# A change to a kernel

A Trainium2 kernel in raw Bass. Each change is traced through the code before it is run; then its result is given, and at the end why.

## The inputs

From the reference program:

~~~python
kernel_name = 'mk_xattn_seq_d4_seqx_r8_3a2d96'
~~~

The reference program's inputs, by name, type and shape:

~~~text
x: float32 [8, 100, 128]
ctx_1024: float32 [8, 1444, 128]
mask_Bx1xSxS2_bf0: bool [8, 1, 100, 1444]
L0_xattn_wq: float32 [128, 128]
L0_xattn_wk: float32 [128, 128]
L0_xattn_wv: float32 [128, 128]
L0_xattn_wo: float32 [128, 128]
L0_xattn_bo: float32 [128]
L0_xattn_gq: float32 [128]
L0_xattn_gkv: float32 [128]
L1_xattn_Wq: float32 [128, 128]
L1_xattn_bq: float32 [128]
L1_xattn_Wk: float32 [128, 128]
L1_xattn_bk: float32 [128]
L1_xattn_Wv: float32 [128, 128]
L1_xattn_bv: float32 [128]
L1_xattn_Wo: float32 [128, 128]
L1_xattn_bo: float32 [128]
L1_xattn_gamma: float32 [128]
L1_xattn_beta: float32 [128]
L2_xattn_Wq: float32 [128, 128]
L2_xattn_bq: float32 [128]
L2_xattn_Wk: float32 [128, 128]
L2_xattn_bk: float32 [128]
L2_xattn_Wv: float32 [128, 128]
L2_xattn_bv: float32 [128]
L2_xattn_W1: float32 [512, 128]
L2_xattn_b1: float32 [512]
L2_xattn_W2: float32 [128, 512]
L2_xattn_b2: float32 [128]
L2_xattn_ln_g: float32 [128]
L2_xattn_ln_b: float32 [128]
L3_xattn_Wq: float32 [128, 128]
L3_xattn_bq: float32 [128]
L3_xattn_Wk: float32 [128, 128]
L3_xattn_bk: float32 [128]
L3_xattn_Wv: float32 [128, 128]
L3_xattn_bv: float32 [128]
L3_xattn_ln_gamma: float32 [128]
L3_xattn_ln_beta: float32 [128]
~~~

## The kernel

This version passes the check below. Parts that the changes do not touch are left out, as marked.

~~~python
from contextlib import ExitStack
import numpy as np
import concourse.bass as bass
from concourse import mybir
F32 = mybir.dt.float32
F16 = mybir.dt.float16
BF16 = mybir.dt.bfloat16
U8 = mybir.dt.uint8
I32 = mybir.dt.int32
ALU = mybir.AluOpType
ACT = mybir.ActivationFunctionType
AX = mybir.AxisListType.X
B, S, D = 8, 100, 128
KEYS = 1444
H, DH = 16, 8
T, HT = 4, 4
QW = HT * S
FF = 512
NCH = 12
# ... lines 20 to 22 left out
GROUPS = [range(0, 4), range(4, 8), range(8, 12)]
SCALE = float(DH) ** -0.5
# ... lines 25 to 31 stand in the diff
COLC = {n: i for i, n in enumerate(["gkv", "bk1", "bk2", "bk3", "bq2", "ffb0", "ffb1", "ffb2", "ffb3"])}
NG = [3, 3, 0, 3]
STEPS = [T * NCH, T * NCH, 0, T * NCH]
EPS = [1e-6, 1e-5, 1e-5, 1e-6]
# ... lines 36 to 48 stand in the diff
    def __init__(self, layer, batch, reg=None, parity=None):
        self.L, self.batch, self.reg = layer, batch, reg
        self.par = batch % 2 if parity is None else parity
    def rows_of(self, tile):
        if self.reg is None:
            return tile[:, self.batch, :]
        return tile[:, bass.ds(self.reg + self.batch if self.batch else self.reg, 1), :].rearrange("s a d -> s (a d)")
def build(nc, ctx_in, x_in, mask_in, w_qkv, w_o, w_1, w_2, rows_in, cols_in, bq_in, headmask_in, heads_in, ident_in, causal_in, out):
    with ExitStack() as es:
        def sb(name, shape, dt=F32):
            return es.enter_context(nc.sbuf_tensor(name, shape, dt))
        def psum(name, banks=1):
            return es.enter_context(nc.psum_tensor(name, [128, 512 * banks], F32))
# ... lines 62 to 64 left out
        wo = sb("wo", [128, 2, D])
        w1 = sb("w1", [128, FF])
        w2 = sb("w2", [128, FF // 128, D])
# ... lines 68 to 70 left out
        rows = sb("rows", [S, len(ROW), D])
        cols = sb("cols", [128, len(COLC)])
# ... lines 73 to 82 left out
        bq2 = sb("bq2", [128, 1])
# ... lines 84 to 87 left out
        maskflag = sb("maskflag", [1, 1], I32)
# ... lines 89 to 91 left out
        maskmax = sb("maskmax", [128, 2, NCH, S], BF16)
# ... lines 93 to 98 left out
        ct = sb("ct", [128, 2, 2, KEYS], F16)
        kf = sb("kf", [128, KEYS])
        kp = sb("kp", [128, 2, KEYS], F16)
        krep = sb("krep", [PARTS + 1, 2, T, KEYS], F16)
        vx = sb("vx", [128, 2, NCH * PAIRS, VW])
        xcur = sb("xcur", [S, D])
        xT = sb("xT", [128, 2, S], F16)
        qf = sb("qf", [PARTS, T, S])
        qs = sb("qs", [PARTS, T, S], F16)
        qmax = sb("qmax", [PARTS, 2, T, HT, S], F16)
        qexp = sb("qexp", [PARTS + 1, 2, T, HT, S], F16)
        mx = sb("mx", [128, T * QW], F16)
        mneg = sb("mneg", [S, H], F16)
        mrow = sb("mrow", [H, S], F16)
# ... lines 113 to 116 left out
        oT = sb("oT", [128, S])
# ... lines 118 to 125 left out
        cx2 = sb("cx2", [128, 2, S])
        k2 = sb("k2", [128, S])
        q2 = sb("q2", [128, S])
        v2 = sb("v2", [S, H, DH + 1])
        kbd2 = sb("kbd2", [128, H, S])
        sc2 = sb("sc2", [S, H, S])
        max2 = sb("max2", [S, H])
        pT2 = sb("pT2", [S, H, S])
        att2 = sb("att2", [S, D])
# ... lines 135 to 144 stand in the diff
            "ctx_loaded": [32, 32, 0, 32], "row_power": [1, 0, 0, 0], "ctx_normal": [1, 0, 0, 0],
            "ct_filled": G, "ct_read": G, "ct_lo": G, "k_filled": G, "k_read": G, "k_lo": G,
            "x_copied": one, "xT_filled": one, "x_hi": one, "x_lo": one, "q_filled": one, "q_read": one,
# ... lines 148 to 154 stand in the diff
            "oT_ready": no2, "wo_filled": no2, "wo_read": no2,
            "var_ready": [0, 1, 0, 1], "rstd_ready": [0, 1, 0, 1], "x_next": no2, "out_ready": [0, 0, 0, 1],
# ... lines 157 to 170 left out
        sem = {name: es.enter_context(nc.semaphore(name)) for name in list(PER) + setup_names}
        READ = {"xT": ("x_lo", 1), "q": ("q_read", 1), "mn": ("mrow_ready", 1), "O": ("o_read", 1),
# ... lines 173 to 183 left out
        def at(engine, name, u, k):
            per = PER[name][u.L]
            value = B * sum(PER[name][:u.L]) + per * u.batch + k
            if u.reg is None or not per:
                return sem[name], max(value, 0)
            if engine not in registers:
                registers[engine] = ([engine.alloc_register(f"count{i}") for i in range(4)], {})
            counts, products = registers[engine]
            if per > 1 and (per not in products or products[per][1] is not u.reg):
                product = products[per][0] if per in products else engine.alloc_register(f"times{per}")
                engine.reg_mul(product, u.reg, per)
                products[per] = (product, u.reg)
            term = products[per][0] if per > 1 else u.reg
            if value == 0:
                return sem[name], term
            counts.append(counts.pop(0))
            engine.reg_add(counts[-1], term, value)
            return sem[name], counts[-1]
# ... lines 202 to 210 left out
        def stage_of(n, units, reg=None, base=0):
            def unit(i):
                if not 0 <= i < len(units):
                    return None
                u = units[i]
                if reg is None:
                    return u
                return Unit(u.L, u.batch - units[base].batch, reg, u.par)
            return Stage(unit(n + 3), unit(n + 2), unit(n + 1), unit(n), unit(n - 1))
        def pipeline(engine, units, run, first=-3, last=None):
            n = first
            last = len(units) if last is None else last
# ... lines 223 to 228 stand in the diff
                        run(stage_of(n + 1, units, b, n), n)
                        leave_loop(n, units, b)
                    n += 4
# ... lines 232 to 247 stand in the diff
        block = es.enter_context(nc.Block())
        @block.sync
        def _(sp):
            for dst, src in ((ident[:, :], ident_in[0]), (xall[:, :, :], x_in.rearrange("b s d -> s b d")),
                             (rows[:, :, :], rows_in), (cols[:, :], cols_in),
                             (wk[:, :, :], w_qkv[:, :, T * PARTS:T * PARTS + D].rearrange("l c n -> c l n")),
                             (wq[:, :, :, :], w_qkv[:, :, 0:T * PARTS].rearrange("l c (t p) -> c l t p", t=T)),
                             (wv[:, :, :], w_qkv[:, :, T * PARTS + D:T * PARTS + 2 * D].rearrange("l c n -> c l n")),
# ... lines 256 to 259 left out
                sp.dma_start(dst, src).then_inc(sem["const_in"], 16)
# ... lines 261 to 270 left out
            def load(u):
                src = batch_of(ctx_in, u)
# ... lines 273 to 275 left out
                sp.dma_start(nat[0:full, :, :], src[0:full * NCH * D].rearrange("(p c d) -> p c d", c=NCH, d=D)).then_inc(sem["ctx_loaded"], 16)
                sp.dma_start(nat[full:full + 1, 0:LONG, :], src[full * NCH * D:KEYS * D].rearrange("(b c d) -> b c d", b=1, d=D)
                             ).then_inc(sem["ctx_loaded"], 16)
            def load2(u):
                src = batch_of(ctx_in, u)
# ... lines 281 to 284 left out
                sp.dma_start(nat2[:, :], src[0:S * D].rearrange("(s d) -> s d", d=D)).then_inc(sem["nat2_in"], 16)
            def replicate(u, g, before, steps):
                _, c0, n, _ = groups()[g]
# ... lines 288 to 292 left out
                for t in range(T):
                    for j, part in enumerate((0, 0, 1)):
                        sp.dma_start(krep[32 * j:32 * j + 32, u.par, t, c0:c0 + n],
                                     kp[32 * t:32 * t + 32, part, c0:c0 + n]).then_inc(sem[f"krep_in{g}"], 16)
            def exp_copies(u, before):
# ... lines 298 to 302 left out
                sp.dma_start(qexp[0:PARTS, u.par, :, :, :].rearrange("p t h s -> p (t h s)"),
                             qmax[:, u.par, :, :, :].rearrange("p t h s -> p (t h s)")).then_inc(sem["qexp_in"], 16)
# ... lines 305 to 311 left out
            def maximum_row(u):
                sp.wait_ge(*at(sp, "mrow_ready", u, 1))
                sp.dma_start(qexp[PARTS:PARTS + 1, u.par, :, :, :].rearrange("o t h s -> o (t h) s"), mrow[:, :]
                             ).then_inc(sem["mrow_in"], 16)
            def store(u):
                dst = batch_of(out, u)
# ... lines 318 to 321 left out
            def stage(s, n):
# ... lines 323 to 327 left out
                if s.prep is not None and s.prep.L == 1:
                    src = batch_of(mask_in, s.prep)
# ... lines 330 to 353 left out
        def _(pool):
            def low_part(u, g, src, dst, reads, done):
                _, c0, n, _ = groups()[g]
# ... lines 357 to 372 left out
            def spread(u, before):
                if before is not None:
                    pool.wait_ge(*at(pool, "smax_used", before, 0))
                    pool.wait_ge(*at(pool, "qexp_in", before, 0))
# ... lines 377 to 411 left out
            for i in range(2):
                pool.memset(vx[:, i, :, :], 0.0).then_inc(sem["pool_ready"], 1)
                pool.wait_ge(sem["pool_ready"], 2 + 2 * i)
                pool.memset(vx[:, i, :, 0:2 * (DH + 1)].rearrange("p a (f e) -> p a f e", f=2)[:, :, :, DH:DH + 1], 1.0
                            ).then_inc(sem["pool_ready"], 1)
                pool.wait_ge(sem["pool_ready"], 3 + 2 * i)
            pool.memset(v2[:, :, DH:DH + 1], 1.0).then_inc(sem["pool_ready"], 1)
            pool.wait_ge(sem["x_power"], 1)
            pool.tensor_tensor(rinv[0:S, 0:B], ssq[0:S, 0:B], half[0:S, 0:B], ALU.pow).then_inc(sem["x_root"], 1)
            pool.wait_ge(sem["vector_ready"], 1)
            pipeline(pool, UNITS, stage)
# ... lines 423 to 436 stand in the diff
                               at(pe, "ctx_loaded", u, PER["ctx_loaded"][u.L]))
                ps = begin(f"ct{g}", u)
                chunks, c0, _, r = groups()[g]
                for c in chunks:
                    to = chunk(c)[0] - c0
                    last = pe.transpose(ps[:, to:to + r], nat[0:r, c, :], ident[0:r, 0:r])
                last.then_inc(sem["ct_filled"], 1)
            def keys(u, g):
                pe.wait_ge(*at(pe, "ct_lo", u, g + 1))
                ps = begin(f"k{g}", u)
                _, c0, n, _ = groups()[g]
# ... lines 448 to 451 left out
            def vals(u, g):
                ps = begin(f"v{g}", u)
                for i, c in enumerate(groups()[g][0]):
                    c0, r = chunk(c)
# ... lines 456 to 471 left out
            def queries(u):
                pe.wait_ge(*at(pe, "x_lo", u, 1))
                ps = begin("q", u)
                for t in range(T):
                    for j, (w, p) in enumerate(((0, 0), (0, 1), (1, 0))):
                        last = pe.matmul(ps[0:PARTS, S * t:S * t + S], wq16[:, w, u.L, t, :], xT[:, p, :],
                                         start=(j == 0), stop=(j == 2))
                last.then_inc(sem["q_filled"], 1)
# ... lines 480 to 509 stand in the diff
                pe.wait_ge(*at(pe, "m_ready", u, 2))
                ps = begin("mn", u)
                pe.transpose(ps[0:H, :].bitcast(F16)[:, 0:S], mneg[:, :], ident16[0:S, 0:S]
                             ).then_inc(sem["mn_filled"], 1)
            def exp_scores(u, j, masks):
                c, t = divmod(j, T)
                c0, r = chunk(c)
# ... lines 517 to 521 left out
                pe.wait_ge(*at(pe, "probs_ready", u, j - SR + 1))
# ... lines 523 to 552 left out
            def project(u):
                pe.wait_ge(*at(pe, "oT_ready", u, 1))
                ps = begin("wo", u)
                pe.matmul(ps[0:S, 0:D], oT[:, :], wo[:, u.L, :], start=True, stop=True).then_inc(sem["wo_filled"], 1)
            def context_input2(u):
                pe.wait_ge(*at(pe, "nat2_in", u, 32))
                ps = begin("cx2", u)
# ... lines 560 to 565 stand in the diff
                    pe.matmul(ps[32 * t:32 * t + 32, S:2 * S], wq[:, 2, t, 0:32], cx2[:, 1, :], start=True, stop=True)
                pe.matmul(ps[0:S, 2 * S:2 * S + D], cx2[:, 0, :], wv[:, 2, :], start=True, stop=True
                          ).then_inc(sem["kqv2_filled"], 1)
            def scores2(u, t):
                if t == 0:
                    pe.wait_ge(*at(pe, "kbd2_ready", u, 1))
                ps = begin(f"s2{t}", u)
                pe.matmul(ps[0:S, 0:QW], q2[:, :], kbd2[:, HT * t:HT * t + HT, :].rearrange("p h s -> p (h s)"),
                          start=True, stop=True).then_inc(sem["s2_filled"], 1)
            def transposed2(u, t):
                if t == 0:
                    pe.wait_ge(*at(pe, "exp2_ready", u, 1))
                ps = begin(f"pt2{t}", u)
                for h in range(HT):
# ... lines 580 to 585 stand in the diff
                                     stop=True)
                last.then_inc(sem["o2_filled"], 1)
            def attention_back2(u):
                pe.wait_ge(*at(pe, "att2_ready", u, 1))
# ... lines 590 to 600 stand in the diff
                last.then_inc(sem["w2_filled"], 1)
            def layer2(s, j):
                if s.att2 is not None:
                    if j == AT2["cx"]:
                        context_input2(s.att2)
                    if j == AT2["kqv"]:
                        keys_queries_values2(s.att2)
# ... lines 608 to 614 left out
                if s.ff2 is not None:
# ... lines 616 to 619 left out
                    if j == AT2_FF["w2"]:
                        feed_forward2(s.ff2)
            def flag_sum():
                pe.wait_ge(sem["mask_counted"], 1)
                ps = begin("flag", None)
                pe.matmul(ps[0:1, 0:1], maskcount[:, :], ones[:, :], start=True, stop=True
                          ).then_inc(sem["flag_filled"], 1)
            def stage(s, n, masks=False):
# ... lines 628 to 634 stand in the diff
                        values(s.post, NSTEP - PVLAG + j)
                    for i in range(NSTEP):
                        if VALUES_AT[i] == j and s.exp is not None:
                            values(s.exp, i)
                    for g in range(3):
                        if s.prep is not None and j == AT[f"ct{g}"]:
# ... lines 641 to 659 left out
                    if s.top is not None and j == AT["mn"]:
                        maximum_rows(s.top)
                    layer2(s, j)
                    if n == FLAG_STAGE and j == NSTEP - 1:
                        flag_sum()
            pe.wait_ge(sem["pool_ready"], 6)
            pe.wait_ge(sem["const_ready"], 1)
# ... lines 667 to 679 stand in the diff
                _, c0, n, _ = groups()[g]
                act.wait_ge(*at(act, "ct_filled", u, g + 1))
                if g == 0:
# ... lines 683 to 691 stand in the diff
                if g == 0:
                    for i in range(3):
                        act.wait_ge(*at(act, f"krep_in{i}", u, 0))
                act.wait_ge(*at(act, "k_filled", u, g + 1))
# ... lines 696 to 711 stand in the diff
                act.copy(maskb[:, :], mask8[:, :]).then_inc(sem["mask_copied"], 1)
# ... lines 713 to 719 stand in the diff
                    act.wait_ge(*(at(act, "x_next", Unit(0, u.batch, u.reg, 0), 1) if u.L == 1 else
                                  at(act, "x2_next", Unit(2, u.batch, u.reg, 0), 1)))
                act.copy(xcur[:, :], u.rows_of(xall)
# ... lines 723 to 733 stand in the diff
                act.wait_ge(*at(act, "sexp_ready", u, j + 1))
                act.activation(probs[0:r, j % PR, :], sexp[j % SR][0:r, 0:QW], ACT.Exp).then_inc(sem["probs_ready"], 1)
            def accumulated(u):
                act.wait_ge(*at(act, "pv_done", u, STEPS[u.L]))
# ... lines 738 to 755 stand in the diff
                        act.activation(sc2[:, :, :], sc2[:, :, :], ACT.Exp).then_inc(sem["exp2_ready"], 1)
# ... lines 757 to 774 stand in the diff
                    if s.exp is not None:
                        exps(s.exp, j)
                    if s.post is not None and j == ACC_AT:
                        accumulated(s.post)
                    for g in range(3):
                        if s.prep is not None and j == AT[f"ct{g}"]:
# ... lines 781 to 796 left out
                    if n == FLAG_STAGE - 1 and j == AT["v2"] + 1:
# ... lines 798 to 800 left out
                    if s.top is not None and j == AT["mn"]:
# ... lines 802 to 808 stand in the diff
            pipeline(act, UNITS, stage)
        @block.vector
        def _(dve):
# ... lines 812 to 817 left out
            def power(u):
                dve.wait_ge(*at(dve, "ctx_loaded", u, 32))
                spans = ((0, 4, ROWS[0]), (4, NCH, ROWS[4]))
                for c0, c1, r in spans:
                    op = dve.tensor_tensor(sq[0:r, c0:c1, :], nat[0:r, c0:c1, :], nat[0:r, c0:c1, :], ALU.mult)
                own("own_power", u, op)
                for c0, c1, r in spans:
                    op = dve.tensor_reduce(ssq[0:r, c0:c1], sq[0:r, c0:c1, :], AX, ALU.add)
                own("own_power", u, op)
                for c0, c1, r in spans:
                    op = dve.tensor_scalar(ssq[0:r, c0:c1], ssq[0:r, c0:c1], 1.0 / D, EPS[0], ALU.mult, ALU.add)
# ... lines 829 to 838 stand in the diff
                dve.wait_ge(*at(dve, "q_spread", u, 0))
                own("own_q", u, dve.tensor_copy(qs[:, :, :], qf[:, :, :]))
# ... lines 841 to 851 stand in the diff
                    op = dve.tensor_tensor(dst, src, dst, ALU.max)
                op.then_inc(sem["smax_used"], 1)
            def maxima(u):
                n = chunk(0)[1]
# ... lines 856 to 862 stand in the diff
                k, own_name, done = (1, "own_2", "var2_ready") if u.L == 2 else (0, "own_ln", "var_ready")
                own(own_name, u, dve.tensor_reduce(mv[:, k, 0:1], src, AX, ALU.add))
                own(own_name, u, dve.scalar_tensor_tensor(out=xn[:, k, :], in0=mv[:, k, 0:1].broadcast_to([S, D]),
                                                          scalar=-1.0 / D, in1=src, op0=ALU.mult, op1=ALU.add))
                own(own_name, u, dve.tensor_tensor_reduce(squared[:, k, :], xn[:, k, :], xn[:, k, :], 1.0, 0.0, ALU.mult,
                                                          ALU.add, mv[:, k, 1:2]))
                dve.tensor_scalar(vare[:, k:k + 1], mv[:, k, 1:2], 1.0 / D, EPS[u.L], ALU.mult, ALU.add
                                  ).then_inc(sem[done], 1)
            def scale(u, dst, done):
                k, own_name, ready = (1, "own_2", "rstd2_ready") if u.L == 2 else (0, "own_ln", "rstd_ready")
                dve.wait_ge(*at(dve, ready, u, 1))
                own(own_name, u, dve.scalar_tensor_tensor(out=xn[:, k, :], in0=xn[:, k, :], scalar=rstd[:, k:k + 1],
                                                          in1=rows[:, ROW[f"g{u.L}"], :], op0=ALU.mult, op1=ALU.mult))
                dve.tensor_tensor(dst, xn[:, k, :], rows[:, ROW[f"b{u.L}"], :], ALU.add).then_inc(sem[done], 1)
            def residual(u):
# ... lines 878 to 884 stand in the diff
                    op = dve.reciprocal(sums[:, f], o[:, f, :, :, (DH + 1) * f + DH])
                own("own_o", u, op)
                for f in range(2):
                    op = dve.tensor_tensor(to[:, f], o[:, f, :, :, (DH + 1) * f:(DH + 1) * f + DH],
                                           sums[:, f].unsqueeze(3).broadcast_to([S, 2, 4, DH]), ALU.mult)
# ... lines 890 to 893 left out
                bv = rows[:, ROW[f"bv{u.L}"], :]
                if u.L == 1:
                    dve.tensor_tensor(oatt[:, 0, :], oatt[:, 0, :], bv, ALU.add).then_inc(sem["o_normal"], 1)
                    return
                own("own_o", u, dve.tensor_tensor(y[:, 0, :], oatt[:, 0, :], bv, ALU.add))
                own("own_o", u, dve.tensor_tensor(y[:, 0, :], y[:, 0, :], residual(u), ALU.add))
# ... lines 900 to 906 stand in the diff
                    dve.tensor_tensor(residual(u), y[:, 0, :], residual(u), ALU.add).then_inc(sem["x_next"], 1)
                    return
                own("own_y", u, dve.tensor_tensor(y[:, 0, :], y[:, 0, :], residual(u), ALU.add))
# ... lines 910 to 920 stand in the diff
                dve.wait_ge(*at(dve, "o2_read", u, 1))
                own("own_2", u, dve.tensor_tensor(y[:, 1, :], oatt[:, 1, :], rows[:, ROW["bv2"], :], ALU.add))
                own("own_2", u, dve.tensor_tensor(y[:, 1, :], y[:, 1, :], residual(u), ALU.add))
# ... lines 924 to 930 stand in the diff
            def layer2(s, j):
                if s.att2 is not None:
                    for t in range(T):
                        if j == AT2[f"s{t}"]:
                            causal2(s.att2, t)
                    if j == AT2["max"]:
                        dve.wait_ge(*at(dve, "s2_read", s.att2, T))
                        dve.tensor_reduce(max2[:, :], sc2[:, :, :], AX, ALU.max, negate=True).then_inc(sem["max2_ready"], 1)
                    if j == AT2["o"] + 1:
                        output2(s.att2)
                    if j == AT2["scale"]:
                        scale(s.att2, att2[:, :], "att2_ready")
                if s.ff2 is not None and j == AT2_FF["w2"] + 1:
                    feed_forward2(s.ff2)
# ... lines 945 to 951 stand in the diff
                        output(s.post)
                    if s.post is not None and s.post.L < 3 and j == AT["wo"] + 1:
                        projected(s.post)
                    if s.prep is not None and j == AT["xT"]:
                        inputs(s.prep)
                    if s.prep is not None and j == AT["q"]:
# ... lines 958 to 974 left out
            dve.memset(krep[PARTS:PARTS + 1, :, :, :], 1.0).then_inc(sem["const_ready"], 1)
# ... lines 976 to 981 left out
            dve.tensor_scalar(bq2[:, :], cols[:, COLC["bq2"]:COLC["bq2"] + 1], SCALE, None, ALU.mult)
# ... lines 983 to 999 left out
def kernel(**inputs):
# ... lines 1001 to 1011 left out
    rows = np.stack([a[row[n]] for n in ROW])
    b1 = a["L2_xattn_b1"].reshape(FF // 128, 128)
    cols = np.stack([a["L0_xattn_gkv"], a["L1_xattn_bk"], a["L2_xattn_bk"], a["L3_xattn_bk"], a["L2_xattn_bq"],
# ... lines 1015 to 1038 left out
~~~

## The check

Each version is built for the chip and then run in the instruction-level simulator with its race detector on. The run must end, and the outputs must be finite and agree with the reference within bounds. A version can fail by a data race, a semaphore race, a deadlock, NaN or inf, wrong values, a read of memory that it has not written, or a refusal by the build. The simulator fills memory that was never written with NaN and refuses most reads of bytes that still belong to an earlier tile.

## Change 1, to the kernel above

~~~diff
--- before.py
+++ after.py
@@ -25,7 +25,7 @@
 MASKED = [-30000.0, -1e30]
 VW = 32
 PAIRS = H // 2
-PR, SR = 6, 2
+PR, SR, MR = 6, 2, 3
 PARTS = 3 * 32
 ROW = {n: i for i, n in enumerate(
     ["gq", "bo0", "bv1", "bo1", "g1", "b1", "bv2", "g2", "b2", "ff2", "bv3", "g3", "b3"])}
@@ -36,13 +36,15 @@
 NSTEP = NCH * T
 AT = {"ct0": 0, "ct1": 2, "ct2": 4, "O": 5, "k0": 8, "OT": 9, "k1": 11, "wo": 12, "k2": 14, "xT": 16, "q": 18,
       "v0": 21, "v1": 23, "v2": 25, "mk0": 27, "mk1": 29, "mk2": 31, "mn": 43}
-AT2 = {"cx": 3, "kqv": 7, "s0": 13, "s1": 15, "s2": 17, "s3": 20, "max": 21, "exp": 28, "pt0": 30, "pt1": 32,
+AT2 = {"cx": 3, "kqv": 7, "s0": 13, "s1": 15, "s2": 17, "s3": 19, "max": 20, "exp": 28, "pt0": 30, "pt1": 32,
        "pt2": 34, "pt3": 36, "o": 38, "scale": 44}
 AT2_FF = {"at": 1, "h": 6, "w2": 10}
+BANK = {"ct0": 0, "ct1": 1, "ct2": 0, "O": 1, "k0": 0, "OT": 1, "k1": 0, "wo": 1, "k2": 0, "xT": 1, "q": 0, "v0": 1,
+        "v1": 0, "v2": 1, "mk0": 0, "mk1": 1, "mk2": 0, "mn": 1, "flag": 1, "at2": 1, "cx2": 0, "h2": 0, "kqv2": 1,
+        "w2": 0, "s20": 0, "s21": 1, "s22": 0, "s23": 1, "pt20": 0, "pt21": 1, "pt22": 0, "pt23": 1, "o2": 0}
 PVLAG = 3
 VALUES_AT = [5, 5, 6, 6] + [j + PVLAG for j in range(4, NSTEP)]
-NPAIR = NSTEP // 2
-MAX_AT = [i * 40 // NPAIR for i in range(NPAIR)]
+MAX_AT = [i * 40 // NSTEP for i in range(NSTEP)]
 MT_AT = 40
 ACC_AT = 3
 class Unit:
@@ -135,10 +137,10 @@
         aT2 = sb("aT2", [128, S])
         hT = sb("hT", [128, FF // 128, S])
         outsb = sb("outsb", [S, D])
-        smax = [psum(f"smax{i}", 2) for i in range(SR)]
+        smax = [psum(f"smax{i}") for i in range(MR)]
         sexp = [psum(f"sexp{i}") for i in range(SR)]
         acc = psum("acc")
-        shared = psum("shared")
+        shared = [psum(f"shared{i}") for i in range(2)]
         G = NG
         one, no2 = [1, 1, 0, 1], [1, 1, 0, 0]
         PER = {
@@ -148,7 +150,7 @@
             "q_parts": one, "q_spread": one, "qexp_in": [16, 16, 0, 16], "v_filled": G, "v_ready": G,
             "mask_loaded": [0, 16, 0, 0], "mask_copied": [0, 1, 0, 0], "mk_filled": [0, 3, 0, 0],
             "mask_ready": [0, 3, 0, 0], "maskexp_in": [0, 32, 0, 0],
-            "smax_ready": [s // 2 for s in STEPS], "smax_used": [s // 2 for s in STEPS], "mt_filled": [2, 2, 0, 2],
+            "smax_ready": STEPS, "smax_used": STEPS, "mt_filled": [2, 2, 0, 2],
             "m_ready": [2, 2, 0, 2], "mn_filled": one, "mrow_ready": one, "mrow_in": [16, 16, 0, 16],
             "sexp_ready": STEPS, "probs_ready": STEPS, "pv_done": STEPS,
             "acc_copied": one, "o_filled": one, "o_read": one, "o_normal": [0, 1, 0, 0], "oT_filled": no2,
@@ -223,6 +225,8 @@
             while n <= last:
                 b0 = units[n].batch if 0 <= n < len(units) else None
                 if b0 == 1 and n + 3 <= last:
+                    for bank in range(2):
+                        await_read(engine, bank)
                     with engine.Fori(1, 4, 2) as b:
                         enter_loop(n, units, b)
                         run(stage_of(n, units, b, n), n)
@@ -232,16 +236,27 @@
                 else:
                     run(stage_of(n, units), n)
                     n += 1
-        held = [None]
+        held = [None, None]
+        def last_uses(s):
+            ends = [(AT["v1"], "v1", s.top), (AT["mk2"], "mk2", s.prep if s.prep.L == 1 else None),
+                    (AT["mn"], "mn", s.top), (AT2["o"], "o2", s.att2)]
+            for _, use, u in sorted((x for x in ends if x[2] is not None), key=lambda x: x[0]):
+                held[BANK[use]] = (use, u)
+        def await_read(pe, bank):
+            if held[bank] is not None:
+                use, u = held[bank]
+                if use == "flag":
+                    pe.wait_ge(sem["flag_ready"], 1)
+                else:
+                    pe.wait_ge(*at(pe, READ[use][0], u, READ[use][1]))
         def enter_loop(n, units, b):
-            if held[0] is not None:
-                use, u = held[0]
-                if use == "mn" and u.reg is None:
-                    held[0] = ("mn", Unit(u.L, u.batch - units[n].batch, b, u.par))
+            if held != [None, None]:
+                last_uses(stage_of(n - 1, units, b, n))
         def leave_loop(n, units, b):
-            if held[0] is not None and held[0][1].reg is not None:
-                use, u = held[0]
-                held[0] = (use, Unit(u.L, u.batch + units[n + 2].batch, None, u.par))
+            for bank in range(2):
+                if held[bank] is not None and held[bank][1].reg is not None:
+                    use, u = held[bank]
+                    held[bank] = (use, Unit(u.L, u.batch + units[n + 2].batch, None, u.par))
         UNITS = [Unit(layer, b) for layer in (0, 1, 3) for b in range(B)]
         FLAG_STAGE = 0
         MASK_STAGES = B - 1, 2 * B - 1
@@ -423,14 +438,9 @@
         @block.tensor
         def _(pe):
             def begin(use, u):
-                if held[0] is not None:
-                    before, v = held[0]
-                    if before == "flag":
-                        pe.wait_ge(sem["flag_ready"], 1)
-                    else:
-                        pe.wait_ge(*at(pe, READ[before][0], v, READ[before][1]))
-                held[0] = (use, u)
-                return shared
+                await_read(pe, BANK[use])
+                held[BANK[use]] = (use, u)
+                return shared[BANK[use]]
             def context(u, g):
                 if g == 0:
                     pe.wait_ge(*at(pe, "ctx_normal", u, 1) if u.L == 0 else
@@ -480,30 +490,29 @@
             def add_mask(ps, tile, which, c, r):
                 return pe.matmul(ps.rearrange("p (h s) -> p h s", h=HT), masked_by[0:r, which, 0:r],
                                  tile[0:r, c, :].unsqueeze(1).broadcast_to([r, HT, S]), start=False, stop=True)
-            def max_scores(u, i, masks):
-                c, t = divmod(2 * i, T)
+            def max_scores(u, j, masks):
+                c, t = divmod(j, T)
                 c0, r = chunk(c)
-                if i == 0:
+                if j == 0:
                     pe.wait_ge(*at(pe, "q_spread", u, 1))
                     pe.wait_ge(*at(pe, "m_ready", u, 0))
                     if masks:
                         pe.wait_ge(*at(pe, "mask_ready", u, 3))
                 if c % 4 == 0 and t == 0:
                     pe.wait_ge(*at(pe, f"krep_in{c // 4}", u, 16 * 12))
-                pe.wait_ge(*at(pe, "smax_used", u, i - 1))
-                for k in range(2):
-                    ps = smax[i % SR][0:r, 512 * k:512 * k + QW]
-                    last = pe.matmul(ps, krep[0:PARTS, u.par, t + k, c0:c0 + r],
-                                     qmax[:, u.par, t + k, :, :].rearrange("p h s -> p (h s)"), start=True, stop=not masks)
-                    if masks:
-                        last = add_mask(ps, maskmax[:, u.par], 0, c, r)
+                pe.wait_ge(*at(pe, "smax_used", u, j - MR + 1))
+                ps = smax[j % MR][0:r, 0:QW]
+                last = pe.matmul(ps, krep[0:PARTS, u.par, t, c0:c0 + r],
+                                 qmax[:, u.par, t, :, :].rearrange("p h s -> p (h s)"), start=True, stop=not masks)
+                if masks:
+                    last = add_mask(ps, maskmax[:, u.par], 0, c, r)
                 last.then_inc(sem["smax_ready"], 1)
             def maxima(u):
                 n = chunk(0)[1]
-                pe.wait_ge(*at(pe, "smax_used", u, STEPS[u.L] // 2))
+                pe.wait_ge(*at(pe, "smax_used", u, NSTEP))
                 for i in range(2):
                     for h in range(8):
-                        last = pe.transpose(smax[0][0:S, 512 * i:512 * i + 512].bitcast(F16)[:, 128 * h:128 * h + n],
+                        last = pe.transpose(smax[i][0:S, :].bitcast(F16)[:, 128 * h:128 * h + n],
                                             mx[0:n, S * (8 * i + h):S * (8 * i + h) + S], ident16[0:n, 0:n])
                     last.then_inc(sem["mt_filled"], 1)
             def maximum_rows(u):
@@ -560,6 +569,7 @@
                 pe.transpose(ps[:, 0:S], nat2[:, :], ident[0:S, 0:S])
                 pe.transpose(ps[:, S:2 * S], x2[:, :], ident[0:S, 0:S]).then_inc(sem["cx2_filled"], 1)
             def keys_queries_values2(u):
+                pe.wait_ge(*at(pe, "cx2_read", u, 1))
                 ps = begin("kqv2", u)
                 pe.matmul(ps[:, 0:S], wk[:, 2, :], cx2[:, 0, :], start=True, stop=True)
                 for t in range(T):
@@ -580,6 +590,7 @@
                     last = pe.transpose(ps[0:S, S * h:S * h + S], sc2[:, HT * t + h, :], ident[0:S, 0:S])
                 last.then_inc(sem["pt2_filled"], 1)
             def values2(u):
+                pe.wait_ge(*at(pe, "pt2_read", u, T))
                 ps = begin("o2", u)
                 for h in range(H):
                     last = pe.matmul(ps[0:S, (DH + 1) * h:(DH + 1) * h + DH + 1], pT2[:, h, :], v2[:, h, :], start=True,
@@ -590,11 +601,13 @@
                 ps = begin("at2", u)
                 pe.transpose(ps[:, 0:S], att2[:, :], ident[0:S, 0:S]).then_inc(sem["at2_filled"], 1)
             def hidden2(u):
+                pe.wait_ge(*at(pe, "at2_read", u, 1))
                 ps = begin("h2", u)
                 for j in range(FF // 128):
                     last = pe.matmul(ps[:, S * j:S * j + S], w1[:, 128 * j:128 * j + 128], aT2[:, :], start=True, stop=True)
                 last.then_inc(sem["h2_filled"], 1)
             def feed_forward2(u):
+                pe.wait_ge(*at(pe, "h2_read", u, FF // 128))
                 ps = begin("w2", u)
                 for j in range(FF // 128):
                     last = pe.matmul(ps[0:S, 0:D], hT[:, j, :], w2[:, j, :], start=(j == 0), stop=(j == FF // 128 - 1))
@@ -628,7 +641,7 @@
                 for j in range(NSTEP):
                     if s.exp is not None:
                         exp_scores(s.exp, j, masks and s.exp.L == 1)
-                    for i in range(NPAIR):
+                    for i in range(NSTEP):
                         if MAX_AT[i] == j and s.top is not None:
                             max_scores(s.top, i, masks and s.top.L == 1)
                     if s.post is not None and j < PVLAG:
@@ -667,13 +680,14 @@
             pe.wait_ge(sem["vector_ready"], 1)
             pipeline(pe, UNITS, stage, last=MASK_STAGES[0] - 1)
             flag = pe.value_load(maskflag[0:1, 0:1])
-            before = held[0]
+            before = list(held)
             with pe.If(flag != 0):
                 pipeline(pe, UNITS, lambda s, n: stage(s, n, masks=True), *MASK_STAGES)
-            held[0] = before
+            held[:] = before
             with pe.Else():
                 pipeline(pe, UNITS, stage, *MASK_STAGES)
             pipeline(pe, UNITS, stage, first=MASK_STAGES[1] + 1)
+            held[:] = [None, None]
         @block.scalar
         def _(act):
             def context(u, g):
@@ -683,9 +697,9 @@
                     act.wait_ge(*at(act, "ct_lo", u, 0))
                 for dst, done in ((ctf[:, c0:c0 + n], False), (ct[:, u.par, 0, c0:c0 + n], True)):
                     if u.L:
-                        op = act.copy(dst, shared[:, 0:n])
+                        op = act.copy(dst, shared[BANK[f"ct{g}"]][:, 0:n])
                     else:
-                        op = act.mul(dst, shared[:, 0:n], cols[:, COLC["gkv"]:COLC["gkv"] + 1])
+                        op = act.mul(dst, shared[BANK[f"ct{g}"]][:, 0:n], cols[:, COLC["gkv"]:COLC["gkv"] + 1])
                 op.then_inc(sem["ct_read"], 1)
             def keys(u, g):
                 _, c0, n, _ = groups()[g]
@@ -696,16 +710,16 @@
                 for dst in (kf[:, c0:c0 + n], kp[:, 0, c0:c0 + n]):
                     if u.L:
                         bk = COLC[f"bk{u.L}"]
-                        op = act.activation(dst, shared[:, 0:n], ACT.Identity, bias=cols[:, bk:bk + 1])
+                        op = act.activation(dst, shared[BANK[f"k{g}"]][:, 0:n], ACT.Identity, bias=cols[:, bk:bk + 1])
                     else:
-                        op = act.copy(dst, shared[:, 0:n])
+                        op = act.copy(dst, shared[BANK[f"k{g}"]][:, 0:n])
                 op.then_inc(sem["k_read"], 1)
             def vals(u, g):
                 chunks, _, _, r = groups()[g]
                 act.wait_ge(*at(act, "v_filled", u, g + 1))
                 a0, a1 = PAIRS * chunks[0], PAIRS * (chunks[-1] + 1)
                 act.copy(vx[0:r, u.par, a0:a1, 0:2 * (DH + 1)].rearrange("p a (f e) -> p a f e", f=2)[:, :, :, 0:DH],
-                         shared[0:r, 0:2 * DH * (a1 - a0)].rearrange("p (a f d) -> p a f d", f=2, d=DH)
+                         shared[BANK[f"v{g}"]][0:r, 0:2 * DH * (a1 - a0)].rearrange("p (a f d) -> p a f d", f=2, d=DH)
                          ).then_inc(sem["v_ready"], 1)
             def mask_bytes(u):
                 act.wait_ge(*at(act, "mask_loaded", u, 16))
@@ -713,7 +727,7 @@
             def mask(u, g):
                 c0, r = GROUPS[g][0], ROWS[GROUPS[g][0]]
                 act.wait_ge(*at(act, "mk_filled", u, g + 1))
-                act.copy(maskmax[0:r, u.par, c0:c0 + 4, :], shared[0:r, :].bitcast(BF16)[:, 0:4 * S].rearrange(
+                act.copy(maskmax[0:r, u.par, c0:c0 + 4, :], shared[BANK[f"mk{g}"]][0:r, :].bitcast(BF16)[:, 0:4 * S].rearrange(
                     "p (c s) -> p c s", c=4)).then_inc(sem["mask_ready"], 1)
             def input_copy(u):
                 if u.L:
@@ -723,11 +737,11 @@
                          ).then_inc(sem["x_copied"], 1)
             def inputs(u):
                 act.wait_ge(*at(act, "xT_filled", u, 1))
-                act.copy(xT[:, 0, :], shared[:, 0:S]).then_inc(sem["x_hi"], 1)
+                act.copy(xT[:, 0, :], shared[BANK["xT"]][:, 0:S]).then_inc(sem["x_hi"], 1)
             def maximum_rows(u):
                 act.wait_ge(*at(act, "mn_filled", u, 1))
                 act.wait_ge(*at(act, "mrow_in", u, 0))
-                act.copy(mrow[:, :], shared[0:H, :].bitcast(F16)[:, 0:S]).then_inc(sem["mrow_ready"], 1)
+                act.copy(mrow[:, :], shared[BANK["mn"]][0:H, :].bitcast(F16)[:, 0:S]).then_inc(sem["mrow_ready"], 1)
             def exps(u, j):
                 r = chunk(j // T)[1]
                 act.wait_ge(*at(act, "pv_done", u, j - PR + 1))
@@ -738,18 +752,18 @@
                 act.copy(osb[:, :], acc[:, 0:QW]).then_inc(sem["acc_copied"], 1)
             def output_back(u):
                 act.wait_ge(*at(act, "oT_filled", u, 1))
-                act.copy(oT[:, :], shared[:, 0:S]).then_inc(sem["oT_ready"], 1)
+                act.copy(oT[:, :], shared[BANK["OT"]][:, 0:S]).then_inc(sem["oT_ready"], 1)
             def layer2(s, j):
                 u = s.att2
                 if u is not None:
                     if j == AT2["cx"]:
                         act.wait_ge(*at(act, "cx2_filled", u, 1))
-                        act.copy(cx2[:, :, :].rearrange("p a s -> p (a s)"), shared[:, 0:2 * S]).then_inc(sem["cx2_read"], 1)
+                        act.copy(cx2[:, :, :].rearrange("p a s -> p (a s)"), shared[BANK["cx2"]][:, 0:2 * S]).then_inc(sem["cx2_read"], 1)
                     if j == AT2["kqv"]:
                         act.wait_ge(*at(act, "kqv2_filled", u, 1))
-                        act.activation(k2[:, :], shared[:, 0:S], ACT.Identity, bias=cols[:, COLC["bk2"]:COLC["bk2"] + 1])
-                        act.activation(q2[:, :], shared[:, S:2 * S], ACT.Identity, bias=bq2[:, :], scale=SCALE)
-                        act.copy(v2[:, :, 0:DH], shared[0:S, 2 * S:2 * S + D].rearrange("s (h d) -> s h d", d=DH)
+                        act.activation(k2[:, :], shared[BANK["kqv2"]][:, 0:S], ACT.Identity, bias=cols[:, COLC["bk2"]:COLC["bk2"] + 1])
+                        act.activation(q2[:, :], shared[BANK["kqv2"]][:, S:2 * S], ACT.Identity, bias=bq2[:, :], scale=SCALE)
+                        act.copy(v2[:, :, 0:DH], shared[BANK["kqv2"]][0:S, 2 * S:2 * S + D].rearrange("s (h d) -> s h d", d=DH)
                                  ).then_inc(sem["kqv2_read"], 1)
                     if j == AT2["exp"]:
                         act.wait_ge(*at(act, "less2_ready", u, 1))
@@ -757,18 +771,18 @@
                     for t in range(T):
                         if j == AT2[f"pt{t}"]:
                             act.wait_ge(*at(act, "pt2_filled", u, t + 1))
-                            act.copy(pT2[:, HT * t:HT * t + HT, :].rearrange("p h s -> p (h s)"), shared[0:S, 0:QW]
+                            act.copy(pT2[:, HT * t:HT * t + HT, :].rearrange("p h s -> p (h s)"), shared[BANK[f"pt2{t}"]][0:S, 0:QW]
                                      ).then_inc(sem["pt2_read"], 1)
                 u = s.ff2
                 if u is not None:
                     if j == AT2_FF["at"]:
                         act.wait_ge(*at(act, "at2_filled", u, 1))
-                        act.copy(aT2[:, :], shared[:, 0:S]).then_inc(sem["at2_read"], 1)
+                        act.copy(aT2[:, :], shared[BANK["at2"]][:, 0:S]).then_inc(sem["at2_read"], 1)
                     if j == AT2_FF["h"]:
                         act.wait_ge(*at(act, "h2_filled", u, 1))
                         for i in range(FF // 128):
                             k = COLC["ffb0"] + i
-                            act.activation(hT[:, i, :], shared[:, S * i:S * i + S], ACT.Gelu, bias=cols[:, k:k + 1]
+                            act.activation(hT[:, i, :], shared[BANK["h2"]][:, S * i:S * i + S], ACT.Gelu, bias=cols[:, k:k + 1]
                                            ).then_inc(sem["h2_read"], 1)
             def stage(s, n):
                 for j in range(NSTEP):
@@ -802,7 +816,7 @@
                         maximum_rows(s.top)
                     if n == FLAG_STAGE and j == NSTEP - 1:
                         act.wait_ge(sem["flag_filled"], 1)
-                        act.copy(maskflag[:, :], shared[0:1, 0:1]).then_inc(sem["flag_ready"], 1)
+                        act.copy(maskflag[:, :], shared[BANK["flag"]][0:1, 0:1]).then_inc(sem["flag_ready"], 1)
             act.wait_ge(sem["pool_ready"], 6)
             act.wait_ge(sem["const_ready"], 1)
             act.wait_ge(sem["vector_ready"], 1)
@@ -829,10 +843,10 @@
                 op.then_inc(sem["row_power"], 1)
             def inputs(u):
                 dve.wait_ge(*at(dve, "x_hi", u, 1))
-                dve.tensor_tensor(xT[:, 1, :], shared[:, 0:S], xT[:, 0, :], ALU.subtract).then_inc(sem["x_lo"], 1)
+                dve.tensor_tensor(xT[:, 1, :], shared[BANK["xT"]][:, 0:S], xT[:, 0, :], ALU.subtract).then_inc(sem["x_lo"], 1)
             def queries(u):
                 dve.wait_ge(*at(dve, "q_filled", u, 1))
-                dve.scalar_tensor_tensor(out=qf[:, :, :], in0=shared[0:PARTS, 0:T * S].rearrange("p (t s) -> p t s", t=T),
+                dve.scalar_tensor_tensor(out=qf[:, :, :], in0=shared[BANK["q"]][0:PARTS, 0:T * S].rearrange("p (t s) -> p t s", t=T),
                                          scalar=SCALE, in1=bqs[:, u.L, :].unsqueeze(2).broadcast_to([PARTS, T, S]),
                                          op0=ALU.mult, op1=ALU.add).then_inc(sem["q_read"], 1)
                 dve.wait_ge(*at(dve, "q_read", u, 1))
@@ -841,11 +855,10 @@
                 dve.tensor_tensor(qs[32:64, :, :], qf[32:64, :, :], qs[32:64, :, :], ALU.subtract
                                   ).then_inc(sem["q_parts"], 1)
             def maximum(u, i):
-                c, t = divmod(2 * i, T)
+                c, t = divmod(i, T)
                 r = chunk(c)[1]
                 dve.wait_ge(*at(dve, "smax_ready", u, i + 1))
-                src = smax[i % SR][0:r, :].rearrange("p (k n) -> p k n", k=2)[:, :, 0:QW]
-                dst = mx[0:r, QW * t:QW * t + 2 * QW].rearrange("p (k n) -> p k n", k=2)
+                src, dst = smax[i % MR][0:r, 0:QW], mx[0:r, QW * t:QW * t + QW]
                 if c == 0:
                     op = dve.tensor_copy(dst, src)
                 else:
@@ -856,7 +869,7 @@
                 for i in range(2):
                     dve.wait_ge(*at(dve, "mt_filled", u, i + 1))
                     dve.tensor_reduce(mneg[:, 8 * i:8 * i + 8],
-                                      smax[0][0:S, 512 * i:512 * i + 512].bitcast(F16).rearrange(
+                                      smax[i][0:S, :].bitcast(F16).rearrange(
                                           "s (h n) -> s h n", h=8)[:, :, 0:n], AX, ALU.max, negate=True
                                       ).then_inc(sem["m_ready"], 1)
             def centre(u, src):
@@ -878,7 +891,7 @@
                 return u.rows_of(xall)
             def output(u):
                 dve.wait_ge(*at(dve, "o_filled", u, 1))
-                o = shared[0:S, :].rearrange("s (a f q v) -> s f a q v", a=2, f=2, q=4)
+                o = shared[BANK["O"]][0:S, :].rearrange("s (a f q v) -> s f a q v", a=2, f=2, q=4)
                 sums = osum[:, 0, :].rearrange("s (a q f) -> s f a q", a=2, q=4)
                 to = oatt[:, 0, :].rearrange("s (a q f d) -> s f a q d", a=2, q=4, f=2)
                 for f in range(2):
@@ -900,7 +913,7 @@
                 centre(u, y[:, 0, :])
             def projected(u):
                 dve.wait_ge(*at(dve, "wo_filled", u, 1))
-                dve.tensor_tensor(y[:, 0, :], shared[0:S, 0:D], rows[:, ROW[f"bo{u.L}"], :], ALU.add
+                dve.tensor_tensor(y[:, 0, :], shared[BANK["wo"]][0:S, 0:D], rows[:, ROW[f"bo{u.L}"], :], ALU.add
                                   ).then_inc(sem["wo_read"], 1)
                 dve.wait_ge(*at(dve, "wo_read", u, 1))
                 if u.L == 0:
@@ -910,11 +923,11 @@
                 centre(u, y[:, 0, :])
             def causal2(u, t):
                 dve.wait_ge(*at(dve, "s2_filled", u, t + 1))
-                dve.tensor_tensor(sc2[:, HT * t:HT * t + HT, :], shared[0:S, 0:QW].rearrange("p (h s) -> p h s", h=HT),
+                dve.tensor_tensor(sc2[:, HT * t:HT * t + HT, :], shared[BANK[f"s2{t}"]][0:S, 0:QW].rearrange("p (h s) -> p h s", h=HT),
                                   causal[:, :].unsqueeze(1).broadcast_to([S, HT, S]), ALU.add).then_inc(sem["s2_read"], 1)
             def output2(u):
                 dve.wait_ge(*at(dve, "o2_filled", u, 1))
-                o = shared[0:S, 0:(DH + 1) * H].rearrange("s (h e) -> s h e", h=H)
+                o = shared[BANK["o2"]][0:S, 0:(DH + 1) * H].rearrange("s (h e) -> s h e", h=H)
                 own("own_2", u, dve.reciprocal(osum[:, 1, :].unsqueeze(2), o[:, :, DH:DH + 1]))
                 dve.tensor_tensor(oatt[:, 1, :].rearrange("s (h d) -> s h d", h=H), o[:, :, 0:DH],
                                   osum[:, 1, :].unsqueeze(2).broadcast_to([S, H, DH]), ALU.mult).then_inc(sem["o2_read"], 1)
@@ -924,7 +937,7 @@
                 centre(u, y[:, 1, :])
             def feed_forward2(u):
                 dve.wait_ge(*at(dve, "w2_filled", u, 1))
-                dve.tensor_tensor(y[:, 1, :], shared[0:S, 0:D], rows[:, ROW["ff2"], :], ALU.add
+                dve.tensor_tensor(y[:, 1, :], shared[BANK["w2"]][0:S, 0:D], rows[:, ROW["ff2"], :], ALU.add
                                   ).then_inc(sem["w2_read"], 1)
                 dve.wait_ge(*at(dve, "w2_read", u, 1))
                 dve.tensor_tensor(residual(u), y[:, 1, :], att2[:, :], ALU.add).then_inc(sem["x2_next"], 1)
@@ -945,7 +958,7 @@
             def stage(s, n):
                 counted.clear()
                 for j in range(NSTEP):
-                    for i in range(NPAIR):
+                    for i in range(NSTEP):
                         if MAX_AT[i] == j and s.top is not None:
                             maximum(s.top, i)
                     if s.post is not None and j == AT["O"] + 1:
~~~

### Trace

1. The hunks, in order.
 - Constants: `MR = 3`; `s3` 20→19, `max` 21→20; new `BANK` map; `MAX_AT` over 48 steps.
 - PSUM: `smax` becomes 3 one-bank tensors, `shared` becomes 2.
 - `PER`: `smax_ready`/`smax_used` 24→48 per unit.
 - Loop handling: `await_read`, `last_uses`, two-entry `held`, `enter_loop`, `leave_loop`.
 - PE: `begin`, `max_scores`, `maxima`, four added waits, the 48-step loop, the If/Else save.
 - ACT and DVE: each `shared` read becomes `shared[BANK[..]]`; `maximum`/`maxima` re-indexed.

2. PSUM space. Before: 2·2 + 2 + 1 + 1 = 8 banks. After: 3 + 2 + 1 + 2 = 8. The fp16 view of one `smax` bank holds 1024 elements, and 8 heads at stride 128 fill exactly that, so `smax[i][0:S, :].bitcast(F16)` fits.

3. `smax` rotation. PE waits `at(pe, "smax_used", u, j - MR + 1)`. At j=3 (slot 0) this is count 1: step 0 has been read. At j=20 (slot 2) it is 18: steps 0..17, including 17, the slot's last user. At j=47 it is 45, which includes step 44. Can the unit boundary skew the slots? 48 mod 3 = 0, so step 0 is slot 0 again. At j=0 `m_ready, u, 0` covers both reductions of the previous unit's transposes in `smax[0]` and `smax[1]`. The transposes themselves follow `smax_used, u, NSTEP`, so all slots are free. The bank reuse holds.

4. Does the in-place maximum in `mx` still see its earlier result? `maximum(i)` reads the segment written by step i-4. The Trainium skill's VectorE page says the drain does not make a same-engine read-after-write safe, so a semaphore is needed. DVE waits `smax_ready` i+1; PE gave that after `smax_used` reached i-2, so steps through i-3 had completed. Step i-4 is among them: for i=20, step 16 lies within steps 0..17. The first copies of a unit overwrite `mx` only after DVE has waited for both `mt_filled` counts. Closed through PE.

5. Schedule of the maxima. `MAX_AT`: i=0,1→j 0; i=2→1; i=47→39, below `MT_AT = 40`. Can PE block on a DVE step that cannot run? Step i needs DVE step i-3, listed at the same or an earlier j, and at most two steps share a j. DVE runs `maximum` first within its j, before its other readers. No cycle forms there.

6. Two shared banks. The uses in issue order, by bank:
 - Bank 0: ct0 0, cx2 3, ct2 4, h2 6, k0 8, w2 10, k1 11, s20 13, k2 14, s22 17, q 18, v1 23, mk0 27, pt20 30, mk2 31, pt22 34, o2 38.
 - Bank 1: at2 1, ct1 2, O 5, kqv2 7, OT 9, wo 12, s21 15, xT 16, s23 19, v0 21, v2 25, mk1 29, pt21 32, pt23 36, mn 43, flag.
 `begin` waits for the read of the previous user of that bank, and PE writes and readers index by the same `BANK[use]`. No writer meets an unfinished reader in straight-line stages.

7. Data waits formerly implied by the single bank. PE operands written by other engines:
 - kqv2 reads `cx2`: wait on `cx2_read` added.
 - o2 reads `pT2`: `pt2_read, T` added.
 - h2 reads `aT2`: `at2_read` added. w2 reads `hT`: `h2_read`, 4, added.
 - `scores2` waits `kbd2_ready`. Its producer's body is left out, but it consumes `k2`, and `kqv2_read` is incremented on the last ACT op of that group.
 - q waits `x_lo`; `wo` waits `oT_ready`; `at2` waits `att2_ready`; keys wait `ct_lo`.
 - `vx`: even without an explicit wait in the values code (left out), v2 sits in bank 1 and a later bank-1 use, mn at j 43 of the same stage, brings in its read before the next stage's values.
 No dropped ordering remains in the printed lines.

8. Write-after-read on those copies. ACT overwrites `cx2`, `pT2`, `aT2`, `hT`, `oT`, `xT` only after the matching `_filled` count, which PE gives after its earlier matmuls on the old data. The Trainium skill's TensorE page says matmuls start and complete in program order. These close.

9. Flag. ACT writes `maskflag`, and `value_load` has no adjacent wait. Flag is in bank 1 in stage 0. The first loop begins at n=1, and just before it both banks go through `await_read`; `held[1]` is flag, so PE waits `flag_ready` ahead of the load.

10. Loop-carried `held`. Loops start at n=1, 9, 17 with b=1, 3. `last_uses` takes stage n-1 in terms of b and sorts v1 (23), mk2 (31), o2 (38), mn (43). Bank 0 ends on the latest of v1/mk2/o2; bank 1 on mn, later than v2 and pt23. Is stage n-1 the same shape as the last stage of the body? For n=17, a unit at offset 2 is batch 3 before b=1 and batch 5 before b=3, which is stage 18's unit. The `Stage` class is left out, so which unit feeds `att2` is not printed. Even with a missed o2 wait, mn waits `m_ready` 2, produced by DVE after its j 39 `output2`, before PE reaches the next ct0. On leaving, `units[n + 2].batch` = 3 is added, matching b=3.

11. Other engines. SP and Pool pipelines are built while `held` is empty; PE ends with `held[:] = [None, None]`, so ACT and DVE add no stray waits. `before = list(held)` copies, and `held[:] = before` gives Else the If's starting state.

12. Layer-2 shift. s3 at 19 and max at 20: DVE's `max` still waits `s2_read`, T = 4; PE issues s23 after q at 18, whose bank is 0. The order is consistent on both engines. New DVE operands are one PSUM input plus one SBUF, which is legal.

13. Weighing. No fault appears in the printed lines; the remaining risk is in left-out lines. The riskiest access is the in-place `mx` maximum with three slots, closed by `pe.wait_ge(*at(pe, "smax_used", u, j - MR + 1))`; next is bank reuse over the loop edge, closed by `await_read` and `last_uses`. The forecast is a pass.

Verdict before the run: it passes the check (chance of passing: 86 in 100).

### Result

The version passed the check.

## Why change 1 passed

A near version failed with a data race:

~~~text
RaceCondition: Single-core race (core 0)
READ(pT2) without proper synchronization with prior op WRITE(pT2) which is Activation instruction #1013, but this READ is only synchronized with Activation instructions through #1012.
Prior Instruction I-18707 : ACT TensorCopy wait:S[pt2_filled]>=4 out=[dt.float32@pT2_set+1200:[[1600, 100], [1, 400]]] in=[dt.float32@shared1_set:[[512, 100], [1, 400]]]  update:S[pt2_read]++1
Current Instruction I-11988 :  PE Matmult out=[dt.float32@shared0_set+108:[[512, 100], [1, 9]]] in=[dt.float32@v2_set+108:[[144, 100], [1, 9]], dt.float32@pT2_set+1200:[[1600, 100], [1, 100]]] start_tensor_calc=True stop_tensor_calc=True tile_size=(128, 128) tile_position=(0, 0) 
~~~

From that version to this one:

~~~diff
--- before.py
+++ after.py
@@ -570,4 +570,5 @@
                 pe.transpose(ps[:, S:2 * S], x2[:, :], ident[0:S, 0:S]).then_inc(sem["cx2_filled"], 1)
             def keys_queries_values2(u):
+                pe.wait_ge(*at(pe, "cx2_read", u, 1))
                 ps = begin("kqv2", u)
                 pe.matmul(ps[:, 0:S], wk[:, 2, :], cx2[:, 0, :], start=True, stop=True)
@@ -590,4 +591,5 @@
                 last.then_inc(sem["pt2_filled"], 1)
             def values2(u):
+                pe.wait_ge(*at(pe, "pt2_read", u, T))
                 ps = begin("o2", u)
                 for h in range(H):
@@ -600,4 +602,5 @@
                 pe.transpose(ps[:, 0:S], att2[:, :], ident[0:S, 0:S]).then_inc(sem["at2_filled"], 1)
             def hidden2(u):
+                pe.wait_ge(*at(pe, "at2_read", u, 1))
                 ps = begin("h2", u)
                 for j in range(FF // 128):
@@ -605,4 +608,5 @@
                 last.then_inc(sem["h2_filled"], 1)
             def feed_forward2(u):
+                pe.wait_ge(*at(pe, "h2_read", u, FF // 128))
                 ps = begin("w2", u)
                 for j in range(FF // 128):
~~~

The place most easily broken is `values2`. With one `shared` bank, `begin("o2", u)` followed the fourth `pt2` use, so its bank wait also covered the last copy into `pT2`. The new map puts `"pt23": 1` and `"o2": 0` in different banks. PE reaches pt22 at step 34, pt23 at 36 and o2 at 38, with no other bank 0 use after 34. So `begin("o2", u)` now waits only for the read of pt22, the third copy, and nothing orders the fourth.

The added `pe.wait_ge(*at(pe, "pt2_read", u, T))` asks for all four. The near version lacks it, and its message shows exactly that gap. The ACT copy waits `pt2_filled` >= 4, reads `shared1` and writes `pT2_set+1200`, which is 12 heads × 100, so heads 12 to 15. The PE matmult reads that address and writes `shared0_set+108`, which is 9 × 12, head 12. Synchronization reached only #1012, one instruction before #1013.

The rule, from the code: a bank wait orders PSUM reuse, and orders an SBUF operand only if the copy that filled it is the read being waited on, or one that the same engine made or waited for before it. The second copy, of pt21, also read bank 1, but ACT made it before the third. The architecture page says engines run in parallel and synchronize only through semaphores. A chip run of the near version is not run; stale or partial `pT2` is possible there.

The trace in hindsight. The forecast was right. Step 7 decided it, with "o2 reads `pT2`: `pt2_read, T` added"; its bank list in step 6 holds the numbers behind the message (pt22 34, o2 38 in bank 0, pt23 36 in bank 1). Step 13 ranked the `mx` maximum as riskiest, while the near run shows the `pT2` read was the place that actually broke; step 7 listed that wait without showing which copy bank 0 would miss. Step 7 on `kbd2_ready` and `vx`, and step 10 on which unit feeds `att2`, rested on left-out lines; the pass settles them for the simulator's check, and says nothing of the chip.

To carry over. When one shared PSUM buffer is split into several, check for each matmul whether the wait for its own bank still covers the copy that filled its SBUF operand. Where neither that wait nor another covers the copy, the matmul needs one that does, such as its own wait on the copy's semaphore.
